# A change to a kernel

A Trainium2 kernel in raw Bass. Each change is traced through the code before it is run; then its result is given, and at the end why.

## The inputs

From the reference program:

~~~python
kernel_name = 'mk_conv_seq_d2_conv_nchw256_r2_a24d8c'
~~~

The reference program's inputs, by name, type and shape:

~~~text
x: float32 [8, 128, 32, 32]
L0_conv_theta_w: float32 [128, 128]
L0_conv_theta_b: float32 [128]
L0_conv_phi_w: float32 [128, 128]
L0_conv_phi_b: float32 [128]
L0_conv_g_w: float32 [128, 128]
L0_conv_g_b: float32 [128]
L0_conv_wz_w: float32 [128, 128]
L0_conv_wz_b: float32 [128]
L0_conv_w: float32 []
L1_conv_Wq: float32 [16, 128]
L1_conv_bq: float32 [16]
L1_conv_Wk: float32 [16, 128]
L1_conv_bk: float32 [16]
L1_conv_Wv: float32 [128, 128]
L1_conv_bv: float32 [128]
L1_conv_gamma: float32 []
L1_conv_Wf: float32 [128, 256]
L1_conv_bf: float32 [128]
~~~

## The kernel

This version passes the check below. Parts that the changes do not touch are left out, as marked.

~~~python
from contextlib import ExitStack
import concourse.bass as bass
from concourse import mybir
B, C, N, CK = 8, 128, 1024, 16
P = 128
HALF = N // 2
TPB = HALF // P
KT = N // P
CPB = 4
ROW = 32
KROWS = 3 * ROW
BLOCKS = []
# ... lines 13 to 22 stand in the diff
PERIOD = 16
LOOP_FROM, LOOP_TRIPS = 20, 5
LOOP_TO = LOOP_FROM + PERIOD * LOOP_TRIPS
LAST_STEP = UNITS + 4
def block_index(layer, b, h):
    return BLOCKS.index((layer, b, h))
def _schedule():
# ... lines 30 to 100 stand in the diff
for _k in range(LAST_STEP):
    for _g in SCHEDULE[_k][0] + SCHEDULE[_k][1]:
# ... lines 103 to 110 stand in the diff
LOAD_X = {0: 1, 6: 2, **{LOOP_FROM + PERIOD * (i - 2) + 7: i + 1 for i in range(2, B - 1)}}
W_THETA, W_PHI, W_G, W_Z, W_F2, W_F1, W_V, W_Q = range(0, 8 * P, P)
W_K = W_Q + CK
W_COLS = 7 * P + 2 * CK
SPLIT_COLS = 5 * P
def build(nc, x, weights_t, columns, qk_bias, g_bias, gates, out):
    f32, f32r = mybir.dt.float32, mybir.dt.float32r
    ALU, ACT, AX = mybir.AluOpType, mybir.ActivationFunctionType, mybir.AxisListType
    with ExitStack() as ctx:
        def sb(name, shape, dt=f32):
            return ctx.enter_context(nc.sbuf_tensor(name, shape, dt))
# ... lines 122 to 138 stand in the diff
        keep = sb("keep", [P, 2])
        ident = sb("ident", [P, P])
        ones = sb("ones", [P, P])
        ones_r = sb("ones_r", [P, P], f32r)
        zero = sb("zero", [P, 1])
        warm = sb("warm", [P, 1])
        x_raw = sb("x_raw", [P, N])
        x_hi = sb("x_hi", [P, N], f32r)
        x_lo = sb("x_lo", [P, N], f32r)
        x_keep_0 = sb("x_keep_0", [P, N])
        x_keep = sb("x_keep", [P, N])
        theta_hi = sb("theta_hi", [P, N], f32r)
        theta_lo = sb("theta_lo", [P, N], f32r)
        phi_hi = sb("phi_hi", [P, N], f32r)
        phi_lo = sb("phi_lo", [P, N], f32r)
        proj_full = sb("proj_full", [P, 2, HALF])
        g_full = sb("g_full", [P, HALF])
        g_hi = sb("g_hi", [P, N], f32r)
        g_lo = sb("g_lo", [P, N], f32r)
        v_full = sb("v_full", [P, HALF])
        v_hi = sb("v_hi", [P, N], f32r)
        v_lo = sb("v_lo", [P, N], f32r)
        q_op = sb("q_op", [KROWS, N], f32r)
        k_op = sb("k_op", [KROWS, N], f32r)
        probs = sb("probs", [P, 2, N])
        pt_hi = sb("pt_hi", [P, 2, KT, HALF], f32r)
        pt_lo = sb("pt_lo", [P, 2, KT, HALF], f32r)
        neg_max = sb("neg_max", [P, 4])
        row_sum = sb("row_sum", [P, 4, TPB])
        r_inv = sb("r_inv", [P, 4, TPB])
        r_hi = sb("r_hi", [P, TPB], f32r)
        r_lo = sb("r_lo", [P, TPB])
        diag_hi = sb("diag_hi", [P, HALF], f32r)
        diag_lo = sb("diag_lo", [P, HALF], f32r)
        r_rows = sb("r_rows", [P, HALF])
        ut = sb("ut", [P, 2, HALF])
        y_full = sb("y_full", [P, HALF])
        y_hi = sb("y_hi", [P, HALF], f32r)
        y_lo = sb("y_lo", [P, HALF], f32r)
        z_full = sb("z_full", [P, HALF])
        z_hi = sb("z_hi", [P, N], f32r)
        z_lo = sb("z_lo", [P, N], f32r)
        f_part = sb("f_part", [P, N])
        o_sb = sb("o_sb", [P, N])
        def theta_of(b):
            return (v_hi, v_lo) if b == 0 else (theta_hi, theta_lo)
# ... lines 185 to 195 stand in the diff
        misc = ctx.enter_context(nc.psum_tensor("misc", [P, HALF], f32))
        weights_loaded = sem("weights_loaded")
        rest_loaded = sem("rest_loaded")
        small_loaded = sem("small_loaded")
        x_loaded = sem("x_loaded")
        ident_ready = sem("ident_ready")
        consts_ready = sem("consts_ready")
# ... lines 203 to 206 left out
        wqk_split = sem("wqk_split")
        setup_done = sem("setup_done")
        wv_split = sem("wv_split")
# ... lines 210 to 216 left out
        pt_lo_ready = sem("pt_lo_ready")
# ... lines 218 to 220 left out
        misc_ready = sem("misc_ready")
        misc_drained = sem("misc_drained")
        op_hi_ready = sem("op_hi_ready")
        proj_split = sem("proj_split")
        first_ready = sem("first_ready")
        first_hi = sem("first_hi")
        x_first = [sem("x_first_0"), sem("x_first_1")]
        x_first_hi = sem("x_first_hi")
# ... lines 229 to 234 stand in the diff
        z_split = sem("z_split")
        out_ready = sem("out_ready")
        stored = [sem("stored_0"), sem("stored_1")]
        def units(k, it):
            return k + 1 + PERIOD * it
        def banks(k, bank, it):
            return 2 * k + bank + 1 + 2 * PERIOD * it
        def blocks(gb, it):
            return gb + 1 + (PERIOD // TPB) * it
        def chunks(gb, c, it):
            return CPB * gb + c + 1 + PERIOD * it
        def groups(group, it):
            n = ORDER[group]
            if not isinstance(it, int) and n < LOOP_GROUPS:
                kind, b, h = group
                n = max(n, ORDER[kind, b + 1, h] - GROUPS_PER_PERIOD)
            return n + 1 + GROUPS_PER_PERIOD * it
        def halves(b, h, it, each=1):
            return each * (2 * b + h + 1) + 2 * each * it
        def ops(kind, b, h, it):
            before = [g for g in ORDER if g[0] in ("q", "k") and ORDER[g] <= ORDER[(kind, b, h)]]
            return len(before) + 4 * it
        def projection(kind, b, h, it):
            return 8 * b + 4 * (kind == "phi") + 2 * h + 2 + 8 * it
        def out_count(gb, it):
            return sum(1 for n in range(gb + 1) if BLOCKS[n][0] == 1) + 2 * it
        def cols(h):
            return slice(h * HALF, (h + 1) * HALF)
        def f(ap):
            return ap.bitcast(f32)
        def steps(engine, emit):
            for k in range(LOOP_FROM):
                emit(k, 0)
            with engine.Fori(0, LOOP_TRIPS) as it:
                for k in range(LOOP_FROM, LOOP_FROM + PERIOD):
                    emit(k, it)
            for k in range(LOOP_TO, LAST_STEP):
                emit(k, 0)
        def slot(gb):
            layer, _, h = BLOCKS[gb]
            return 2 * layer + h
        def last_of_slot(gb):
            layer, b, h = BLOCKS[gb]
            return block_index(layer, b - 1, h) if b else gb - PERIOD // TPB
# ... lines 279 to 284 stand in the diff
        block = ctx.enter_context(nc.Block())
        @block.sync
# ... lines 287 to 296 stand in the diff
                    sp.wait_ge(x_kept, b + it)
                    sp.dma_start(x_raw[:, :], x[b + it]).then_inc(x_loaded, 16)
                gb = drained_block(k)
                if gb is not None and BLOCKS[gb][0] == 1:
                    _, b, h = BLOCKS[gb]
                    sp.wait_ge(out_ready, out_count(gb, it))
                    sp.dma_start(out[b + it, :, cols(h)], o_sb[:, cols(h)]).then_inc(stored[h], 16)
            steps(sp, emit)
            for h in range(2):
                sp.wait_ge(stored[h], 16 * B)
        @block.tensor
        def _(pe):
            def three(dst, hi_l, lo_l, hi_r, lo_r):
                nc.tensor.matmul(dst, hi_l, hi_r, start=True, stop=False)
                nc.tensor.matmul(dst, hi_l, lo_r, start=False, stop=False)
                return nc.tensor.matmul(dst, lo_l, hi_r, start=False, stop=True)
            def unit_scores(k, it):
                layer, b, h = BLOCKS[k // TPB]
# ... lines 315 to 325 stand in the diff
                        (t_hi, t_lo), (p_hi, p_lo) = theta_of(b), phi_of(b)
                        last = three(dst, t_hi[:, queries], t_lo[:, queries], p_hi[:, cols(half)], p_lo[:, cols(half)])
                    else:
                        q0 = h * HALF + t * P
                        last = nc.tensor.matmul(dst, q_of(b)[0:KROWS, q0:q0 + P], k_of(b)[0:KROWS, cols(half)],
                                                start=True, stop=True)
                last.then_inc(scores_ready, 1)
            def unit_transposes(k, it):
                pe.wait_ge(probs_ready, units(k, it))
                for bank in range(2):
                    if k >= 1:
                        pe.wait_ge(pt_lo_ready, banks(k - 1, bank, it))
                    for n in range(4 * bank, 4 * bank + 4):
                        last = nc.tensor.transpose(trans[:, n * P:(n + 1) * P], probs[:, k % 2, n * P:(n + 1) * P],
                                                   ident[:, :])
                    last.then_inc(trans_ready, 1)
# ... lines 342 to 358 stand in the diff
                if ORDER[group]:
                    pe.wait_ge(misc_drained, ORDER[group] + GROUPS_PER_PERIOD * it)
                if kind in ("theta", "phi"):
                    w0 = W_THETA if kind == "theta" else W_PHI
                    pe.wait_ge(x_split, 2 * (b + 1) + 2 * it)
                    last = three(misc[:, :], w_hi[:, w0:w0 + P], w_lo[:, w0:w0 + P], x_hi[:, cols(h)], x_lo[:, cols(h)])
# ... lines 365 to 377 stand in the diff
                        last = nc.tensor.transpose(misc[:, n * P:(n + 1) * P], ut[:, h, n * P:(n + 1) * P], ident[:, :])
                elif kind == "z":
                    pe.wait_ge(y_split, halves(b, h, it, 2))
                    last = three(misc[:, :], w_hi[:, W_Z:W_Z + P], w_lo[:, W_Z:W_Z + P], y_hi[:, :], y_lo[:, :])
                elif kind in ("q", "k"):
                    i = 0 if kind == "q" else 1
                    pe.wait_ge(z_split, halves(b, h, it, 2))
                    last = three(misc[0:KROWS, :], wqk_hi[:, i, :], wqk_lo[:, i, :], z_hi[:, cols(h)], z_lo[:, cols(h)])
                elif kind == "f":
                    last = three(misc[:, :], w_hi[:, W_F2:W_F2 + P], w_lo[:, W_F2:W_F2 + P],
                                 z_hi[:, cols(h)], z_lo[:, cols(h)])
                elif kind == "r":
                    pe.wait_ge(diag_ready, 2 * out_count(block_index(1, b, h), it))
# ... lines 391 to 399 stand in the diff
            for h in range(2):
                pe.wait_ge(x_split, h + 1)
                for i, w0 in enumerate((W_THETA, W_PHI)):
                    three(scores[:, i, cols(h)], w_hi[:, w0:w0 + P], w_lo[:, w0:w0 + P],
                          x_hi[:, cols(h)], x_lo[:, cols(h)]).then_inc(first_ready, 1)
            def emit(k, it):
                if 0 <= k < UNITS:
                    unit_scores(k, it)
# ... lines 408 to 416 stand in the diff
                    small(group, it)
                for gb in range(len(BLOCKS)):
                    for c in range(CPB):
                        if VALUE_STEPS[gb][c] == k:
                            value_chunk(gb, c, it)
                for group in after:
                    small(group, it)
                if 0 <= k - 1 < UNITS:
                    unit_transposes(k - 1, it)
            steps(pe, emit)
# ... lines 427 to 433 stand in the diff
                act.wait_ge(x_first[h], 16)
                nc.scalar.activation(x_hi[:, cols(h)], x_raw[:, cols(h)], ACT.Copy).then_inc(x_first_hi, 1)
            act.wait_ge(small_loaded, 64)
            for n, (h, i) in enumerate(((0, 0), (0, 1), (1, 0), (1, 1))):
                act.wait_ge(first_ready, n + 1)
                hi, _ = theta_of(0) if i == 0 else phi_of(0)
                nc.scalar.activation(hi[:, cols(h)], scores[:, i, cols(h)], ACT.Identity,
                                     bias=col[:, i:i + 1]).then_inc(first_hi, 1)
            def unit_exp(k, it):
                gb, t = divmod(k, TPB)
                act.wait_ge(max_ready, units(k, it))
                if k >= 2:
                    act.wait_ge(trans_ready, banks(k - 2, 1, it))
                if t == 0 and gb >= 5:
                    act.wait_ge(r_inv_ready, blocks(last_of_slot(gb), it))
                nc.scalar.activation(probs[:, k % 2, :], scores[:, k % 2, :], ACT.Exp, bias=neg_max[:, k % 4:k % 4 + 1],
                                     accum_out=row_sum[:, slot(gb), t:t + 1]).then_inc(probs_ready, 1)
            def unit_hi(k, it):
                gb, t = divmod(k, TPB)
                for bank in range(2):
                    act.wait_ge(trans_ready, banks(k, bank, it))
                    if t == 0 and bank == 0 and gb >= 2:
                        act.wait_ge(pv_done, chunks(gb - 2, CPB - 1, it))
                    nc.scalar.activation(pt_hi[:, gb % 2, 4 * bank:4 * bank + 4, t * P:(t + 1) * P],
                                         trans[:, cols(bank)].rearrange("p (n q) -> p n q", n=4),
# ... lines 459 to 467 stand in the diff
                        act.wait_ge(proj_split, projection(kind, b, h, it) - 4)
                    nc.scalar.activation(proj_full[:, h, :], misc[:, :], ACT.Identity,
                                         bias=col[:, c:c + 1]).then_inc(misc_drained, 1)
                elif kind in ("q", "k"):
                    dst, c = (q_of(b), 0) if kind == "q" else (k_of(b), 1)
# ... lines 473 to 482 stand in the diff
                act.wait_ge(x_split, 2 * b + 2 + 2 * it)
                if b >= 2:
                    act.wait_ge(misc_drained, groups(("z", b - 1, 1), it))
                dst = x_keep_0 if b == 0 else x_keep
                nc.scalar.activation(dst[:, :], x_raw[:, :], ACT.Identity, scale=keep[:, 0:1],
                                     bias=keep[:, 1:2]).then_inc(x_kept, 1)
            def emit(k, it):
                gb = drained_block(k)
                if gb is not None and BLOCKS[gb][0] == 0:
                    _, b, h = BLOCKS[gb]
                    act.wait_ge(pv_done, chunks(gb, CPB - 1, it))
                    if b > 0:
                        act.wait_ge(misc_ready, groups(("y", b - 1, h), it))
                    nc.scalar.activation(ut[:, h, :], accum[:, :], ACT.Copy).then_inc(accum_drained, 1)
                if 0 <= k - 2 < UNITS:
                    unit_hi(k - 2, it)
                if 0 <= k - 1 < UNITS:
                    unit_exp(k - 1, it)
                for group in SCHEDULE[k][0] + SCHEDULE[k][1]:
                    small(group, it)
# ... lines 503 to 508 left out
        def _(dve):
            nc.vector.memset(ones[:, :], 1.0).then_inc(consts_ready, 1)
            nc.vector.memset(ones_r[:, :].bitcast(f32), 1.0).then_inc(consts_ready, 1)
            nc.vector.memset(wqk[:, :, :, :], 0.0).then_inc(wqk_made, 1)
            dve.wait_ge(weights_loaded, 16)
            nc.vector.tensor_copy(w_hi[:, 0:2 * P], w_all[:, 0:2 * P]).then_inc(w_split, 1)
            dve.wait_ge(w_split, 1)
            nc.vector.tensor_tensor(w_lo[:, 0:2 * P], w_all[:, 0:2 * P], f(w_hi[:, 0:2 * P]),
                                    ALU.subtract).then_inc(w_split, 1)
            for h in range(2):
                dve.wait_ge(x_first_hi, h + 1)
                nc.vector.tensor_tensor(x_lo[:, cols(h)], x_raw[:, cols(h)], f(x_hi[:, cols(h)]),
                                        ALU.subtract).then_inc(x_split, 1)
            dve.wait_ge(small_loaded, 64)
            for n, (h, i) in enumerate(((0, 0), (0, 1), (1, 0), (1, 1))):
                dve.wait_ge(first_hi, n + 1)
                hi, lo = theta_of(0) if i == 0 else phi_of(0)
                nc.vector.scalar_tensor_tensor(lo[:, cols(h)], scores[:, i, cols(h)], col[:, i:i + 1], f(hi[:, cols(h)]),
                                               ALU.add, ALU.subtract).then_inc(proj_split, 2)
# ... lines 528 to 534 stand in the diff
                    for n in range(3):
                        nc.vector.tensor_scalar(wqk[:, i, n, 0:CK], w_all[:, w0:w0 + CK], scale, None,
                                                ALU.mult).then_inc(wqk_made, 1)
                dve.wait_ge(wqk_made, 7)
                flat = wqk[:, :, :, :].rearrange("p i n c -> p i (n c)")
                nc.vector.tensor_copy(wqk_hi[:, :, :], flat).then_inc(wqk_split, 1)
                dve.wait_ge(wqk_split, 1)
                nc.vector.tensor_tensor(wqk_lo[:, :, :], flat, f(wqk_hi[:, :, :]), ALU.subtract).then_inc(wqk_split, 1)
# ... lines 543 to 548 left out
            def unit_lo(k, it):
                gb, t = divmod(k, TPB)
                for bank in range(2):
                    dve.wait_ge(pt_hi_ready, banks(k, bank, it))
                    if t == 0 and bank == 0 and gb >= 2:
                        dve.wait_ge(pv_done, chunks(gb - 2, CPB - 1, it))
                    at = (slice(None), gb % 2, slice(4 * bank, 4 * bank + 4), slice(t * P, (t + 1) * P))
                    nc.vector.tensor_tensor(pt_lo[at], trans[:, cols(bank)].rearrange("p (n q) -> p n q", n=4),
                                            f(pt_hi[at]), ALU.subtract).then_inc(pt_lo_ready, 1)
            def small(group, it):
                kind, b, h = group
                if kind in ("theta", "phi", "f", "r"):
                    return
                if kind in ("q", "k"):
                    dve.wait_ge(op_hi_ready, ops(kind, b, h, it))
                    dst, c, r0 = (q_of(b), 0, ROW) if kind == "q" else (k_of(b), 1, 2 * ROW)
                    rows = slice(r0, r0 + ROW)
                    nc.vector.scalar_tensor_tensor(dst[rows, cols(h)], misc[rows, :], qk_b[rows, c:c + 1],
                                                   f(dst[rows, cols(h)]), ALU.add,
                                                   ALU.subtract).then_inc(misc_drained, 1)
                    return
# ... lines 570 to 583 stand in the diff
                    gb = block_index(0, b, h)
                    dve.wait_ge(r_inv_ready, blocks(gb, it))
                    nc.vector.tensor_tensor(y_full[:, :].rearrange("p (n c) -> p n c", n=4), four,
                                            r_inv[:, slot(gb), :].unsqueeze(2).broadcast_to([P, 4, P]),
                                            ALU.mult).then_inc(misc_drained, 1)
                elif kind == "z":
                    if 2 * b + h:
                        dve.wait_ge(z_split, halves(b, h, it, 2) - 2)
                    dve.wait_ge(x_kept, b + 1 + it)
                    keep_of = x_keep_0 if b == 0 else x_keep
# ... lines 594 to 607 stand in the diff
                    _, b, h = BLOCKS[gb]
                    dve.wait_ge(pv_done, chunks(gb, CPB - 1, it))
                    dve.wait_ge(misc_drained, groups(("r", b, h), it))
                    if b > 0:
                        dve.wait_ge(stored[h], 16 * b + 16 * it)
                    nc.vector.tensor_tensor(o_sb[:, cols(h)], accum[:, :], r_rows[:, :],
# ... lines 614 to 620 stand in the diff
                    dve.wait_ge(probs_ready, units(TPB * gb + TPB - 1, it))
# ... lines 622 to 630 stand in the diff
                for group in SCHEDULE[k][1]:
                    small(group, it)
            steps(dve, emit)
        @block.gpsimd
        def _(pool):
            nc.gpsimd.memset(zero[:, :], 0.0).then_inc(zero_ready, 1)
            nc.gpsimd.memset(ident[:, :], 0.0).then_inc(ident_ready, 1)
            pool.wait_ge(zero_ready, 1)
            def round_to(hi, full):
# ... lines 640 to 646 stand in the diff
            def parts(full, hi, lo, done, count):
                round_to(hi, full).then_inc(done, 1)
                pool.wait_ge(done, count - 1)
                nc.gpsimd.tensor_tensor(lo, full, f(hi), ALU.subtract).then_inc(done, 1)
            def small(group, it):
# ... lines 652 to 657 stand in the diff
                    parts(proj_full[:, h, :], hi[:, cols(h)], lo[:, cols(h)], proj_split, projection(kind, b, h, it))
                    return
                if kind == "g":
                    if b > 0:
# ... lines 662 to 668 stand in the diff
                    parts(v_full[:, :], hi[:, cols(h)], lo[:, cols(h)], v_split, halves(b, h, it, 2))
                elif kind == "y":
                    if 2 * b + h:
                        last = ("z", b, 0) if h else ("z", b - 1, 1)
                        pool.wait_ge(misc_ready, groups(last, it))
# ... lines 674 to 680 stand in the diff
                if k in SPLIT_X:
                    split_x(SPLIT_X[k], it)
                gb = summed_block(k - 1)
                if gb is not None and BLOCKS[gb][0] == 1:
                    _, b, h = BLOCKS[gb]
                    n = out_count(gb, 0)
                    pool.wait_ge(r_inv_ready, blocks(gb, it))
                    if n > 1 or not isinstance(it, int):
                        last = ORDER["r", b, 0] if h else ORDER["r", b - 1, 1] if b else ORDER["r", b, 1] - GROUPS_PER_PERIOD
                        pool.wait_ge(misc_ready, last + 1 + GROUPS_PER_PERIOD * it)
                    round_to(r_hi[:, :], r_inv[:, slot(gb), :]).then_inc(r_split, 1)
                    pool.wait_ge(r_split, 2 * n - 1 + 4 * it)
                    nc.gpsimd.tensor_tensor(r_lo[:, :], r_inv[:, slot(gb), :], f(r_hi[:, :]), ALU.subtract).then_inc(r_split, 1)
                    pool.wait_ge(r_split, 2 * n + 4 * it)
                    eye = ident[:, :].unsqueeze(1).broadcast_to([P, TPB, P])
                    for diag, r in ((diag_hi, f(r_hi[:, :])), (diag_lo, r_lo[:, :])):
                        nc.gpsimd.tensor_tensor(diag[:, :].rearrange("p (n q) -> p n q", n=TPB), eye,
                                                r.unsqueeze(2).broadcast_to([P, TPB, P]), ALU.mult).then_inc(diag_ready, 1)
                for group in SCHEDULE[k][0] + SCHEDULE[k][1]:
                    small(group, it)
# ... lines 701 to 703 left out
            rest = slice(2 * P, SPLIT_COLS)
            pool.wait_ge(rest_loaded, 16)
            nc.gpsimd.tensor_copy(w_hi[:, rest], w_all[:, rest]).then_inc(rest_split, 1)
            pool.wait_ge(rest_split, 1)
            nc.gpsimd.tensor_tensor(w_lo[:, rest], w_all[:, rest], f(w_hi[:, rest]), ALU.subtract).then_inc(rest_split, 1)
            pool.wait_ge(small_loaded, 64)
            nc.gpsimd.tensor_scalar(keep[:, 0:1], gate[:, 0:1], -1.0, 1.0, ALU.mult, ALU.add).then_inc(keep_made, 1)
            nc.gpsimd.tensor_tensor(keep[:, 1:2], gate[:, 0:1], col[:, 2:3], ALU.mult).then_inc(keep_made, 1)
            steps(pool, emit)
def kernel(x, L0_conv_theta_w, L0_conv_theta_b, L0_conv_phi_w, L0_conv_phi_b, L0_conv_g_w, L0_conv_g_b,
# ... lines 714 to 725 left out
    arrays = {
        "x": np.ascontiguousarray(a(x).reshape(B, C, N)),
        "weights_t": np.ascontiguousarray(np.concatenate(
# ... lines 729 to 743 left out
~~~

## The check

Each version is built for the chip and then run in the instruction-level simulator with its race detector on. The run must end, and the outputs must be finite and agree with the reference within bounds. A version can fail by a data race, a semaphore race, a deadlock, NaN or inf, wrong values, a read of memory that it has not written, or a refusal by the build. The simulator fills memory that was never written with NaN and refuses most reads of bytes that still belong to an earlier tile.

## Change 1, to the kernel above

~~~diff
--- before.py
+++ after.py
@@ -13,10 +13,9 @@
 for _i in range(B + 2):
     if _i < B:
         BLOCKS.append((0, _i, 0))
-    if 0 <= _i - 2:
-        BLOCKS.append((1, _i - 2, 1))
-    if _i < B:
-        BLOCKS.append((0, _i, 1))
+    _between = [(1, _i - 2, 1)] if 0 <= _i - 2 else []
+    _second = [(0, _i, 1)] if _i < B else []
+    BLOCKS += _second + _between if _i == B - 1 else _between + _second
     if 0 <= _i - 1 < B:
         BLOCKS.append((1, _i - 1, 0))
 UNITS = TPB * len(BLOCKS)
@@ -30,71 +29,92 @@
     at = {k: ([], []) for k in range(LAST_STEP)}
     def put(k, when, *groups):
         at[k][when].extend(groups)
-    put(0, 0, ("g", 0, 0))
-    put(1, 0, ("g", 0, 1))
-    put(2, 0, ("setup", 0, 0))
+    put(0, 1, ("g", 0, 0), ("g", 0, 1))
+    put(1, 1, ("g", 0, 2), ("g", 0, 3))
     put(4, 1, ("theta", 1, 0))
     put(5, 1, ("theta", 1, 1))
     put(6, 1, ("phi", 1, 0))
     put(7, 0, ("phi", 1, 1))
     put(8, 0, ("y", 0, 0))
-    put(9, 0, ("z", 0, 0))
-    put(12, 0, ("g", 1, 0))
-    put(12, 1, ("y", 0, 1))
-    put(13, 0, ("g", 1, 1))
-    put(13, 1, ("z", 0, 1))
-    put(14, 0, ("k", 0, 0))
-    put(14, 1, ("k", 0, 1))
-    put(15, 0, ("q", 0, 0))
-    put(15, 1, ("f", 0, 0))
-    put(16, 0, ("q", 0, 1))
+    put(9, 1, ("z", 0, 0))
+    put(10, 0, ("setup", 0, 0))
+    put(10, 1, ("k", 0, 0))
+    put(11, 0, ("q", 0, 0))
+    put(11, 1, ("g", 1, 0))
+    put(12, 0, ("y", 0, 1))
+    put(12, 1, ("g", 1, 1))
+    put(13, 0, ("g", 1, 2))
+    put(13, 1, ("g", 1, 3))
+    put(14, 0, ("z", 0, 1))
+    put(14, 1, ("v", 0, 0))
+    put(15, 0, ("v", 0, 1))
+    put(15, 1, ("k", 0, 1))
+    put(16, 0, ("f", 0, 0))
     put(16, 1, ("theta", 2, 0))
     put(17, 0, ("theta", 2, 1))
     put(17, 1, ("phi", 2, 0))
-    put(18, 0, ("f", 0, 1))
-    put(18, 1, ("phi", 2, 1))
-    put(19, 0, ("v", 0, 0))
-    put(19, 1, ("v", 0, 1))
+    put(18, 0, ("phi", 2, 1))
+    put(18, 1, ("q", 0, 1))
+    put(19, 0, ("v", 0, 2))
+    put(19, 1, ("v", 0, 3))
     for i in range(2, B):
         k = LOOP_FROM + PERIOD * (i - 2)
         put(k, 0, ("y", i - 1, 0))
+        put(k, 1, ("f", i - 2, 1))
         put(k + 1, 1, ("z", i - 1, 0))
         put(k + 2, 0, ("g", i, 0))
         put(k + 2, 1, ("y", i - 1, 1))
-        put(k + 3, 1, ("g", i, 1))
+        put(k + 3, 0, ("g", i, 1))
+        put(k + 3, 1, ("g", i, 2))
+        put(k + 4, 0, ("g", i, 3))
         put(k + 4, 1, ("z", i - 1, 1))
         put(k + 5, 0, ("r", i - 2, 0))
+        if i == B - 1:
+            continue
         put(k + 6, 0, ("q", i - 1, 0))
         put(k + 7, 0, ("f", i - 1, 0))
         put(k + 7, 1, ("k", i - 1, 0))
         put(k + 8, 1, ("k", i - 1, 1))
         put(k + 9, 1, ("q", i - 1, 1))
         put(k + 10, 1, ("r", i - 2, 1))
-        if i + 1 < B:
-            put(k + 11, 1, ("theta", i + 1, 0))
-            put(k + 12, 1, ("theta", i + 1, 1))
-            put(k + 13, 0, ("phi", i + 1, 0))
-            put(k + 13, 1, ("phi", i + 1, 1))
-        put(k + 14, 1, ("v", i - 1, 0))
-        put(k + 15, 0, ("f", i - 1, 1))
-        put(k + 15, 1, ("v", i - 1, 1))
-    t = LOOP_FROM + PERIOD * (B - 2)
-    put(t - 1, 1, ("y", B - 1, 0))
-    put(t, 0, ("z", B - 1, 0))
-    put(t, 1, ("y", B - 1, 1))
-    put(t + 1, 0, ("k", B - 1, 0))
-    put(t + 1, 1, ("z", B - 1, 1))
-    put(t + 2, 0, ("q", B - 1, 0))
-    put(t + 2, 1, ("k", B - 1, 1))
-    put(t + 3, 0, ("r", B - 2, 0))
-    put(t + 3, 1, ("q", B - 1, 1))
-    put(t + 4, 0, ("v", B - 1, 0))
-    put(t + 4, 1, ("v", B - 1, 1))
-    put(t + 5, 1, ("f", B - 1, 0))
-    put(t + 6, 1, ("r", B - 2, 1))
-    put(t + 9, 0, ("f", B - 1, 1))
-    put(t + 11, 0, ("r", B - 1, 0))
-    put(t + 14, 1, ("r", B - 1, 1))
+        put(k + 11, 1, ("theta", i + 1, 0))
+        put(k + 12, 1, ("theta", i + 1, 1))
+        put(k + 13, 0, ("phi", i + 1, 0))
+        put(k + 13, 1, ("phi", i + 1, 1))
+        put(k + 14, 0, ("v", i - 1, 0))
+        put(k + 14, 1, ("v", i - 1, 1))
+        put(k + 15, 0, ("v", i - 1, 2))
+        put(k + 15, 1, ("v", i - 1, 3))
+    t = LOOP_FROM + PERIOD * (B - 3)
+    put(t + 7, 0, ("q", B - 2, 0))
+    put(t + 7, 1, ("k", B - 2, 0))
+    put(t + 8, 0, ("k", B - 2, 1))
+    put(t + 8, 1, ("v", B - 2, 0))
+    put(t + 9, 0, ("v", B - 2, 1))
+    put(t + 9, 1, ("v", B - 2, 2))
+    put(t + 10, 0, ("y", B - 1, 0))
+    put(t + 10, 1, ("v", B - 2, 3))
+    put(t + 11, 0, ("f", B - 2, 0))
+    put(t + 11, 1, ("z", B - 1, 0))
+    put(t + 12, 0, ("q", B - 2, 1))
+    put(t + 12, 1, ("f", B - 2, 1))
+    put(t + 13, 0, ("k", B - 1, 0))
+    put(t + 13, 1, ("q", B - 1, 0))
+    put(t + 14, 0, ("y", B - 1, 1))
+    put(t + 14, 1, ("r", B - 3, 1))
+    put(t + 15, 0, ("v", B - 1, 0))
+    put(t + 15, 1, ("z", B - 1, 1))
+    put(t + 16, 0, ("v", B - 1, 1))
+    put(t + 16, 1, ("f", B - 1, 0))
+    put(t + 17, 0, ("k", B - 1, 1))
+    put(t + 17, 1, ("q", B - 1, 1))
+    put(t + 18, 0, ("v", B - 1, 2))
+    put(t + 18, 1, ("v", B - 1, 3))
+    put(t + 19, 0, ("f", B - 1, 1))
+    put(t + 19, 1, ("r", B - 2, 0))
+    put(t + 23, 1, ("r", B - 2, 1))
+    put(t + 27, 1, ("r", B - 1, 0))
+    put(t + 30, 1, ("r", B - 1, 1))
     return at
 SCHEDULE = _schedule()
 ORDER = {}
@@ -103,8 +123,7 @@
         ORDER[_g] = len(ORDER)
 LOOP_GROUPS = sum(len(SCHEDULE[k][0] + SCHEDULE[k][1]) for k in range(LOOP_FROM))
 GROUPS_PER_PERIOD = sum(len(SCHEDULE[k][0] + SCHEDULE[k][1]) for k in range(LOOP_FROM, LOOP_FROM + PERIOD))
-HURRIED = {0: (6, 6, 7, 7), 1: (10, 10, 11, 11), 27: (114, 114, 115, 115), 28: (118, 118, 119, 119),
-           29: (122, 122, 123, 123), 30: (126, 126, 127, 127), 31: (130, 130, 130, 130)}
+HURRIED = {0: (6, 6, 7, 7), 1: (10, 10, 11, 11), 30: (126, 126, 127, 127), 31: (128, 128, 130, 131)}
 VALUE_STEPS = [HURRIED.get(gb, tuple(TPB * gb + 6 + c for c in range(CPB))) for gb in range(len(BLOCKS))]
 SPLIT_X = {2: 1, 15: 2, **{LOOP_FROM + PERIOD * (i - 2) + 9: i + 1 for i in range(2, B - 1)}}
 KEEP_X = {0: 0, 5: 1, **{LOOP_FROM + PERIOD * (i - 2) + 6: i for i in range(2, B)}}
@@ -122,17 +141,15 @@
         def sem(name):
             return ctx.enter_context(nc.semaphore(name))
         w_all = sb("w_all", [P, W_COLS])
-        w_hi = sb("w_hi", [P, SPLIT_COLS], f32r)
-        w_lo = sb("w_lo", [P, SPLIT_COLS], f32r)
+        w_parts = sb("w_parts", [P, 2, SPLIT_COLS], f32r)
+        w_hi, w_lo = w_parts[:, 0, :], w_parts[:, 1, :]
         wqk = sb("wqk", [P, 2, 3, ROW])
         wqk_hi = sb("wqk_hi", [P, 2, KROWS], f32r)
         wqk_lo = sb("wqk_lo", [P, 2, KROWS], f32r)
         wv = sb("wv", [P, P])
-        wv_hi = sb("wv_hi", [P, P], f32r)
-        wv_lo = sb("wv_lo", [P, P], f32r)
-        v_bias = sb("v_bias", [P, P])
+        wv_parts = sb("wv_parts", [P, 2, P], f32r)
+        f_bias = sb("f_bias", [P, 1])
         g_bias_rows = sb("g_bias_rows", [P, P])
-        bv_cols = sb("bv_cols", [P, P])
         col = sb("col", [P, 5])
         qk_b = sb("qk_b", [P, 2])
         gate = sb("gate", [P, 2])
@@ -185,11 +202,13 @@
         def phi_of(b):
             return (z_hi, z_lo) if b == 0 else (phi_hi, phi_lo)
         def q_of(b):
-            return theta_hi if b == B - 1 else q_op
+            return {B - 2: theta_lo, B - 1: theta_hi}.get(b, q_op)
         def k_of(b):
-            return phi_hi if b == B - 1 else k_op
+            return {B - 2: phi_lo, B - 1: phi_hi}.get(b, k_op)
         def v_of(b):
-            return (g_hi, g_lo) if b == B - 1 else (v_hi, v_lo)
+            return {B - 2: (x_hi, x_lo), B - 1: (g_hi, g_lo)}.get(b, (v_hi, v_lo))
+        def f_of(b):
+            return x_keep_0 if b == B - 2 else f_part
         scores = ctx.enter_context(nc.psum_tensor("scores", [P, 2, N], f32))
         trans = ctx.enter_context(nc.psum_tensor("trans", [P, N], f32))
         accum = ctx.enter_context(nc.psum_tensor("accum", [P, HALF], f32))
@@ -229,6 +248,8 @@
         r_split = sem("r_split")
         keep_made = sem("keep_made")
         diag_ready = sem("diag_ready")
+        g_biased = sem("g_biased")
+        v_copied = sem("v_copied")
         g_split = sem("g_split")
         v_split = sem("v_split")
         y_split = sem("y_split")
@@ -279,6 +300,10 @@
         def drained_block(k):
             ended = [gb for gb in range(len(BLOCKS)) if VALUE_STEPS[gb][-1] == k - 1]
             return ended[0] if ended else None
+        def value_quarter(kind, quarter):
+            full = (g_full if kind == "g" else v_full)[:, :].rearrange("p (q n c) -> p q n c", q=2, n=2)
+            main, cross = (misc[:, :].rearrange("p (n s c) -> p n s c", n=2, s=2)[:, :, s, :] for s in (0, 1))
+            return full[:, quarter % 2, :, :], main, cross
         def summed_block(k):
             gb, off = divmod(k - 5, TPB)
             return gb if off == 0 and 0 <= gb < len(BLOCKS) else None
@@ -287,10 +312,7 @@
         def _(sp):
             for h in range(2):
                 sp.dma_start(x_raw[:, cols(h)], x[0, :, cols(h)]).then_inc(x_first[h], 16)
-            sp.dma_start(col[:, :], columns).then_inc(small_loaded, 16)
-            sp.dma_start(qk_b[:, :], qk_bias).then_inc(small_loaded, 16)
-            sp.dma_start(gate[:, :], gates.partition_broadcast(P)).then_inc(small_loaded, 16)
-            sp.dma_start(g_bias_rows[:, :], g_bias.partition_broadcast(P)).then_inc(small_loaded, 16)
+            sp.dma_start(w_all[:, 2 * P:W_COLS], weights_t[:, 2 * P:W_COLS]).then_inc(rest_loaded, 16)
             def emit(k, it):
                 if k in LOAD_X:
                     b = LOAD_X[k]
@@ -315,11 +337,16 @@
                 t = k % TPB
                 if k >= 2:
                     pe.wait_ge(probs_ready, units(k - 2, it))
-                if t == 0 and layer == 0:
+                if k == 0:
+                    pe.wait_ge(proj_split, 6)
+                elif t == 0 and layer == 0:
                     pe.wait_ge(proj_split, projection("phi", b, 1, it))
                 if t == 0 and layer == 1:
-                    pe.wait_ge(misc_drained, groups(("q", b, 0) if h == 0 else ("q", b, 1), it))
+                    ops = [("q", b, h)] + [("k", b, 0), ("k", b, 1)]
+                    pe.wait_ge(misc_drained, groups(max(ops, key=ORDER.get), it))
                 for half in range(2):
+                    if k == 0 and half == 1:
+                        pe.wait_ge(proj_split, 8)
                     dst = scores[:, k % 2, cols(half)]
                     if layer == 0:
                         queries = slice(TPB * h + t, N, KT)
@@ -342,17 +369,26 @@
             def value_chunk(gb, c, it):
                 layer, b, h = BLOCKS[gb]
                 hi, lo = (g_hi, g_lo) if layer == 0 else v_of(b)
+                last_block = gb == len(BLOCKS) - 1
                 if c == 0:
-                    pe.wait_ge(pt_lo_ready, banks(TPB * gb + TPB - 1, 1, it))
+                    if not last_block:
+                        pe.wait_ge(pt_lo_ready, banks(TPB * gb + TPB - 1, 1, it))
                     pe.wait_ge(g_split if layer == 0 else v_split, halves(b, 1, it, 2))
                     if gb:
                         pe.wait_ge(accum_drained, blocks(gb - 1, it))
-                for n in range(2 * c, 2 * c + 2):
+                tiles, queries = range(2 * c, 2 * c + 2), slice(0, HALF)
+                if last_block:
+                    pair, part = divmod(c, 2)
+                    if part == 0:
+                        pe.wait_ge(pt_lo_ready, banks(TPB * gb + 2 * pair + 1, 1, it))
+                    tiles, queries = range(4 * part, 4 * part + 4), slice(pair * 2 * P, (pair + 1) * 2 * P)
+                dst = accum[:, queries]
+                for n in tiles:
                     tile = slice(n * P, (n + 1) * P)
-                    p_hi, p_lo = pt_hi[:, gb % 2, n, :], pt_lo[:, gb % 2, n, :]
-                    nc.tensor.matmul(accum[:, :], hi[:, tile], p_hi, start=(n == 0), stop=False)
-                    nc.tensor.matmul(accum[:, :], hi[:, tile], p_lo, start=False, stop=False)
-                    last = nc.tensor.matmul(accum[:, :], lo[:, tile], p_hi, start=False, stop=(n == KT - 1))
+                    p_hi, p_lo = pt_hi[:, gb % 2, n, queries], pt_lo[:, gb % 2, n, queries]
+                    nc.tensor.matmul(dst, hi[:, tile], p_hi, start=(n == 0), stop=False)
+                    nc.tensor.matmul(dst, hi[:, tile], p_lo, start=False, stop=False)
+                    last = nc.tensor.matmul(dst, lo[:, tile], p_hi, start=False, stop=(n == KT - 1))
                 last.then_inc(pv_done, 1)
             def small(group, it):
                 kind, b, h = group
@@ -365,13 +401,15 @@
                 elif kind in ("g", "v"):
                     if kind == "g":
                         pe.wait_ge(x_split, 2 * (b + 1) + 2 * it)
-                        m_hi, m_lo, r_h, r_l = x_hi, x_lo, w_hi[:, W_G:W_G + P], w_lo[:, W_G:W_G + P]
+                        m_hi, m_lo, w = x_hi, x_lo, w_parts[:, :, W_G:W_G + P]
                     else:
-                        pe.wait_ge(z_split, halves(b, h, it, 2))
-                        m_hi, m_lo, r_h, r_l = z_hi, z_lo, wv_hi[:, :], wv_lo[:, :]
-                    for n in range(4):
-                        tile = slice(h * HALF + n * P, h * HALF + (n + 1) * P)
-                        last = three(misc[:, n * P:(n + 1) * P], m_hi[:, tile], m_lo[:, tile], r_h, r_l)
+                        pe.wait_ge(z_split, halves(b, h // 2, it, 2))
+                        m_hi, m_lo, w = z_hi, z_lo, wv_parts[:, :, :]
+                    for n in range(2):
+                        tile = slice((2 * h + n) * P, (2 * h + n + 1) * P)
+                        c0 = 2 * n * P
+                        nc.tensor.matmul(misc[:, c0:c0 + 2 * P], m_hi[:, tile], w, start=True, stop=False)
+                        last = nc.tensor.matmul(misc[:, c0:c0 + P], m_lo[:, tile], w[:, 0, :], start=False, stop=True)
                 elif kind == "y":
                     pe.wait_ge(accum_drained, blocks(block_index(0, b, h), it))
                     for n in range(4):
@@ -391,9 +429,9 @@
                     nc.tensor.matmul(misc[:, :], ones_r[:, :], diag_hi[:, :], start=True, stop=False)
                     last = nc.tensor.matmul(misc[:, :], ones_r[:, :], diag_lo[:, :], start=False, stop=True)
                 else:
-                    pe.wait_ge(consts_ready, 4)
+                    pe.wait_ge(consts_ready, 3)
                     nc.tensor.matmul(misc[:, 0:P], w_all[:, W_V:W_V + P], w_all[:, W_F1:W_F1 + P], start=True, stop=True)
-                    last = nc.tensor.matmul(misc[:, P:2 * P], bv_cols[:, :], w_all[:, W_F1:W_F1 + P],
+                    last = nc.tensor.matmul(misc[:, P:P + 1], w_all[:, W_F1:W_F1 + P], col[:, 3:4],
                                             start=True, stop=True)
                 last.then_inc(misc_ready, 1)
             pe.wait_ge(w_split, 2)
@@ -408,9 +446,9 @@
                 if k == 0:
                     pe.wait_ge(rest_split, 2)
                     pe.wait_ge(ident_ready, 2)
+                if k == 10:
+                    pe.wait_ge(wqk_split, 2)
                 if k == 14:
-                    pe.wait_ge(wqk_split, 2)
-                if k == 19:
                     pe.wait_ge(wv_split, 2)
                 before, after = SCHEDULE[k]
                 for group in before:
@@ -427,7 +465,10 @@
         @block.scalar
         def _(act):
             act.dma_start(w_all[:, 0:2 * P], weights_t[:, 0:2 * P]).then_inc(weights_loaded, 16)
-            act.dma_start(w_all[:, 2 * P:W_COLS], weights_t[:, 2 * P:W_COLS]).then_inc(rest_loaded, 16)
+            act.dma_start(col[:, :], columns).then_inc(small_loaded, 16)
+            act.dma_start(qk_b[:, :], qk_bias).then_inc(small_loaded, 16)
+            act.dma_start(gate[:, :], gates.partition_broadcast(P)).then_inc(small_loaded, 16)
+            act.dma_start(g_bias_rows[:, :], g_bias.partition_broadcast(P)).then_inc(small_loaded, 16)
             act.wait_ge(consts_ready, 1)
             nc.scalar.activation(warm[:, :], ones[:, 0:1], ACT.Exp)
             for h in range(2):
@@ -459,9 +500,15 @@
                                          ACT.Copy).then_inc(pt_hi_ready, 1)
             def small(group, it):
                 kind, b, h = group
-                if kind not in ("theta", "phi", "q", "k", "f", "r"):
+                if kind not in ("theta", "phi", "v", "q", "k", "f", "r"):
                     return
                 act.wait_ge(misc_ready, groups(group, it))
+                if kind == "v":
+                    quarter, main, _ = value_quarter(kind, h)
+                    if 2 * b + h // 2 and h % 2 == 0:
+                        act.wait_ge(v_split, halves(b, h // 2, it, 2) - 2)
+                    nc.scalar.activation(quarter, main, ACT.Copy).then_inc(v_copied, 1)
+                    return
                 if kind in ("theta", "phi"):
                     c = 0 if kind == "theta" else 1
                     if projection(kind, b, h, 0) > 4:
@@ -473,10 +520,13 @@
                     nc.scalar.activation(dst[0:KROWS, cols(h)], misc[0:KROWS, :], ACT.Identity,
                                          bias=qk_b[0:KROWS, c:c + 1]).then_inc(op_hi_ready, 1)
                 elif kind == "f":
-                    if b > 0:
-                        act.wait_ge(out_ready, out_count(block_index(1, b - 1, h), it))
-                    nc.scalar.activation(f_part[:, cols(h)], misc[:, :], ACT.Identity,
-                                         bias=col[:, 4:5]).then_inc(misc_drained, 1)
+                    if b > 0 and b != B - 2:
+                        last = (1, b - 2 if b == B - 1 else b - 1, h)
+                        act.wait_ge(out_ready, out_count(block_index(*last), it))
+                    if (b, h) == (0, 0):
+                        act.wait_ge(setup_done, 1)
+                    nc.scalar.activation(f_of(b)[:, cols(h)], misc[:, :], ACT.Identity,
+                                         bias=f_bias[:, :]).then_inc(misc_drained, 1)
                 else:
                     nc.scalar.activation(r_rows[:, :], misc[:, :], ACT.Copy).then_inc(misc_drained, 1)
             def keep_x(b, it):
@@ -528,7 +578,6 @@
             def late_setup():
                 dve.wait_ge(rest_loaded, 16)
                 dve.wait_ge(consts_ready, 2)
-                nc.vector.tensor_scalar(bv_cols[:, :], ones[:, :], col[:, 3:4], None, ALU.mult).then_inc(consts_ready, 1)
                 nc.vector.tensor_scalar(qk_b[:, 0:1], qk_b[:, 0:1], CK ** -0.5, None, ALU.mult).then_inc(consts_ready, 1)
                 dve.wait_ge(wqk_made, 1)
                 for i, (w0, scale) in enumerate(((W_Q, CK ** -0.5), (W_K, 1.0))):
@@ -570,14 +619,16 @@
                 dve.wait_ge(misc_ready, groups(group, it))
                 four = misc[:, :].rearrange("p (n c) -> p n c", n=4)
                 if kind in ("g", "v"):
-                    full, bias, split = (g_full, g_bias_rows, g_split) if kind == "g" else (v_full, v_bias, v_split)
-                    if 2 * b + h:
-                        dve.wait_ge(split, halves(b, h, it, 2) - 2)
-                    if kind == "v" and (b, h) == (0, 0):
-                        dve.wait_ge(setup_done, 1)
-                    nc.vector.tensor_tensor(full[:, :].rearrange("p (n c) -> p n c", n=4), four,
-                                            bias[:, :].unsqueeze(1).broadcast_to([P, 4, P]),
-                                            ALU.add).then_inc(misc_drained, 1)
+                    quarter, main, cross = value_quarter(kind, h)
+                    if kind == "g":
+                        if 2 * b + h // 2 and h % 2 == 0:
+                            dve.wait_ge(g_split, halves(b, h // 2, it, 2) - 2)
+                        nc.vector.tensor_tensor(quarter, main, g_bias_rows[:, :].unsqueeze(1).broadcast_to([P, 2, P]),
+                                                ALU.add).then_inc(g_biased, 1)
+                        dve.wait_ge(g_biased, 4 * b + h + 1 + 4 * it)
+                    else:
+                        dve.wait_ge(v_copied, 4 * b + h + 1 + 4 * it)
+                    nc.vector.tensor_tensor(quarter, cross, quarter, ALU.add).then_inc(misc_drained, 1)
                 elif kind == "y":
                     if 2 * b + h:
                         dve.wait_ge(y_split, halves(b, h, it, 2) - 2)
@@ -594,14 +645,14 @@
                     nc.vector.scalar_tensor_tensor(z_full[:, :], misc[:, :], gate[:, 0:1], keep_of[:, cols(h)],
                                                    ALU.mult, ALU.add).then_inc(misc_drained, 1)
                 else:
-                    nc.vector.tensor_scalar(v_bias[:, :], misc[:, P:2 * P], gate[:, 1:2], None,
-                                            ALU.mult).then_inc(setup_done, 1)
+                    nc.vector.scalar_tensor_tensor(f_bias[:, :], misc[:, P:P + 1], gate[:, 1:2], col[:, 4:5],
+                                                   ALU.mult, ALU.add).then_inc(setup_done, 1)
                     nc.vector.tensor_scalar(wv[:, :], misc[:, 0:P], gate[:, 1:2], None,
                                             ALU.mult).then_inc(misc_drained, 1)
                     dve.wait_ge(misc_drained, groups(group, it))
-                    nc.vector.tensor_copy(wv_hi[:, :], wv[:, :]).then_inc(wv_split, 1)
+                    nc.vector.tensor_copy(wv_parts[:, 0, :], wv[:, :]).then_inc(wv_split, 1)
                     dve.wait_ge(wv_split, 1)
-                    nc.vector.tensor_tensor(wv_lo[:, :], wv[:, :], f(wv_hi[:, :]), ALU.subtract).then_inc(wv_split, 1)
+                    nc.vector.tensor_tensor(wv_parts[:, 1, :], wv[:, :], f(wv_parts[:, 0, :]), ALU.subtract).then_inc(wv_split, 1)
             def emit(k, it):
                 gb = drained_block(k)
                 if gb is not None and BLOCKS[gb][0] == 1:
@@ -614,7 +665,7 @@
                                             ALU.mult).then_inc(accum_drained, 1)
                     dve.wait_ge(accum_drained, blocks(gb, it))
                     dve.wait_ge(misc_drained, groups(("f", b, h), it))
-                    nc.vector.tensor_tensor(o_sb[:, cols(h)], o_sb[:, cols(h)], f_part[:, cols(h)],
+                    nc.vector.tensor_tensor(o_sb[:, cols(h)], o_sb[:, cols(h)], f_of(b)[:, cols(h)],
                                             ALU.add).then_inc(out_ready, 1)
                 gb = summed_block(k)
                 if gb is not None:
@@ -622,9 +673,9 @@
                     nc.vector.reciprocal(r_inv[:, slot(gb), :], row_sum[:, slot(gb), :]).then_inc(r_inv_ready, 1)
                 if 0 <= k - 2 < UNITS:
                     unit_lo(k - 2, it)
-                for n, group in enumerate(SCHEDULE[k][0]):
-                    if group[0] == "setup":
-                        late_setup()
+                if k == 2:
+                    late_setup()
+                for group in SCHEDULE[k][0]:
                     small(group, it)
                 if 0 <= k < UNITS:
                     unit_max(k, it)
@@ -640,7 +691,7 @@
                 return nc.gpsimd.tensor_tensor(hi, full, zero[:, :].broadcast_to([P, full.shape[1]]), ALU.add)
             def split_x(b, it):
                 pool.wait_ge(x_loaded, 16 * b + 16 * it)
-                pool.wait_ge(misc_ready, groups(("g", b - 1, 1), it))
+                pool.wait_ge(misc_ready, groups(("g", b - 1, 3), it))
                 round_to(x_hi[:, :], x_raw[:, :]).then_inc(x_split, 1)
                 pool.wait_ge(x_split, 2 * b + 1 + 2 * it)
                 nc.gpsimd.tensor_tensor(x_lo[:, :], x_raw[:, :], f(x_hi[:, :]), ALU.subtract).then_inc(x_split, 1)
@@ -652,6 +703,10 @@
                 kind, b, h = group
                 if kind not in ("theta", "phi", "g", "v", "y", "z"):
                     return
+                if kind in ("g", "v"):
+                    if h % 2 == 0:
+                        return
+                    h = h // 2
                 pool.wait_ge(misc_drained, groups(group, it))
                 if kind in ("theta", "phi"):
                     hi, lo = (theta_hi, theta_lo) if kind == "theta" else (phi_hi, phi_lo)
@@ -662,7 +717,7 @@
                         pool.wait_ge(pv_done, chunks(block_index(0, b - 1, 1), CPB - 1, it))
                     parts(g_full[:, :], g_hi[:, cols(h)], g_lo[:, cols(h)], g_split, halves(b, h, it, 2))
                 elif kind == "v":
-                    if b > 0:
+                    if b > 0 and b != B - 2:
                         last = (0, b, 1) if b == B - 1 else (1, b - 1, 1)
                         pool.wait_ge(pv_done, chunks(block_index(*last), CPB - 1, it))
                     hi, lo = v_of(b)
@@ -674,7 +729,7 @@
                     parts(y_full[:, :], y_hi[:, :], y_lo[:, :], y_split, halves(b, h, it, 2))
                 else:
                     if b > 0:
-                        last = ("f", b - 1, 1) if h else ("v", b - 1, 0)
+                        last = ("f", b - 1, 1) if h else ("v", b - 1, 1)
                         pool.wait_ge(misc_ready, groups(last, it))
                     parts(z_full[:, :], z_hi[:, cols(h)], z_lo[:, cols(h)], z_split, halves(b, h, it, 2))
             def emit(k, it):
~~~

### Trace

1. The hunks in order.
- BLOCKS: for `_i == B - 1`, (0,7,1) now comes before (1,5,1).
- `_schedule`: g and v become four quarters each, setup moves to step 10, and the tail is rewritten up to `t + 30`.
- HURRIED: new chunk steps; block 31 gets `(128, 128, 130, 131)`.
- SBUF: `w_parts`, `wv_parts` and `f_bias` replace separate hi/lo tensors, `v_bias` and `bv_cols`.
- `q_of`/`k_of`/`v_of`/`f_of`: batch 6 borrows theta_lo, phi_lo, x_hi/x_lo and x_keep_0.
- Semaphores `g_biased` and `v_copied`; helper `value_quarter` on misc.
- DMAs: the rest of the weights goes to SP, the small loads to ACT.
- PE: first-score waits, last-block value chunks, quarter matmuls, the setup matmul.
- ACT: v copy, f bias. DVE: quarter adds, setup, `late_setup` at k 2. Pool: splits on odd quarters.

2. Block numbering. i=0 gives 2 blocks, i=1 gives 3, and i=2..6 give 4 each, so i=7 starts at 25. Then 25=(0,7,0), 26=(0,7,1), 27=(1,5,1), 28=(1,6,0), 29=(1,6,1), 30=(1,7,0), 31=(1,7,1). `len(BLOCKS)` is 32 and UNITS is 4*32 = 128. `LAST_STEP = UNITS + 4` is untouched and equals 132. LOOP_TO is 20 + 16*5 = 100.

3. First scores. DVE adds 2 to `proj_split` in the order theta h0, phi h0, theta h1, phi h1. Unit 0 queries stride over all N, so both theta halves are needed: value 6 covers them and phi h0. The second half waits for 8, which covers phi h1. Closed by `pe.wait_ge(proj_split, 8)`.

4. Quarter matmuls. `misc[:, c0:c0 + 2 * P]` takes hi times [w_hi, w_lo] with start=True, 256 fp32 columns. Then `misc[:, c0:c0 + P]` adds lo times w_hi. For n=1 the start at column 256 clears the bits of the bank: does that lose n=0's sums? The Trainium skill's PSUM page says that `first_mm` clears bits and not data, and n=0 has no further matmul. The sums survive.

5. Draining quarters. g: DVE writes main plus bias to the quarter, waits `g_biased` at 4b+h+1, then adds cross. v: ACT copies main, and DVE waits `v_copied` at the same count before adding cross. misc is released only by the second add. Each `vector` add has one PSUM input, main or cross. The even quarter of each half waits for the previous split before reusing g_full or v_full; Pool splits after the odd quarter's `misc_drained`. The counts agree: 4 increments per batch, +4 per trip.

6. Setup. `consts_ready` now has ones, ones_r and qk_b, three increments, matching `pe.wait_ge(consts_ready, 3)`. `misc[:, P:P + 1]` is W_F1^T times col 3, and DVE forms `f_bias` from it. ACT's first f waits `setup_done` at 1. `wv_split` is awaited at PE step 14, where v(0,0) first runs, and `wqk_split` at step 10 before k(0,0). DVE reaches `late_setup` at k 2 and drains the setup group at step 10, so neither wait is circular.

7. Borrowed buffers. q(6,0) is at step 107. The last reader of theta_lo is the score matmul of unit 107 (block 26), which PE issues before that group in the same emit. ACT writes theta_lo after the group's `misc_ready`, and the TensorE page says that matmuls complete in program order. x_hi is rewritten after v(6,1) at step 109, while g(7,3) at step 104 was its last reader. f(7,1) at step 119 needs the drain of block 27, whose chunks end at 117 and which drains at 118. No cycle there.

8. r groups in the tail. Block 31's sums are taken at k=129 (`k - 5` = 124), Pool makes the diagonals at k=130, and r(7,1) sits at step 130. Block 30's r_rows user drains at 128. In order.

9. Last-block value chunks. c=0,1 cover queries 0..255, c=2,3 queries 256..511; each pair starts at n=0 and stops at n=7. Pair 0 waits for unit 125's pt_lo, which DVE writes at step 127. Pair 1 waits for unit 127, written at step 129, and its first chunk is at step 130. Pair 0 is finished when pair 1's start clears the bits. The arithmetic closes.

10. Is block 31 drained after its last chunk? The chunk c=3 is emitted at step 131. The drain is found by `VALUE_STEPS[gb][-1] == k - 1`, so it needs k = 132. The tail loop is `for k in range(LOOP_TO, LAST_STEP)`, that is 100..131. Step 132 is emitted on no engine. With the old `31: (130, 130, 130, 130)` the drain was at k = 131, the last step, so the old numbers fitted exactly.

11. What follows. DVE's emit never forms `o_sb` for (1,7,1), and `out_ready` stops at 15. SP's emit uses the same `drained_block(k)`, so it never issues the store of `out[7, :, cols(1)]`. Stores on `stored[1]` come from blocks (1,b,1) for b=0..6, seven DMAs at 16 each: 112. After `steps(sp, emit)` SP executes `sp.wait_ge(stored[h], 16 * B)` for h=1, needing 128. No printed line adds the missing 16.

12. Could something else supply it? `stored[h]` is incremented only at the store line shown, and DVE only waits on it. The left-out stretches cover, among other things, semaphore declarations, `unit_max` and engine endings rather than the SP block, whose tail is printed. h=0 does reach 128: block 30 ends at HURRIED step 127 and drains at 128.

13. Ranking. The certain fault, on every schedule, is SP waiting for a 128 that stays at 112. The earlier places traced (bank bits, quarter hand-off, borrowed buffers) closed, and no race or refusal was found before it. The forecast is a hang at the end of the kernel, with the last half of batch 7 never stored.

Verdict before the run: it deadlocks (chance of passing: 3 in 100).

### Result

The version deadlocked.

~~~text
DeadlockException: Deadlock detected!
simulate(): machine quiescent with 5 timeline(s) still parked — deadlock:
  The program has branches, so an instruction said to be still to come may never run.
  Core 0: SP is stuck at I-4492 (UnconditionalBranch, just after kernel.py:325): stored_1 (Sem144) is 112 and must be >= 128. Everything found on this core that adds to it has run; SP I-99 (DMACopy, kernel.py:325) is the last in program order.
  Core 0: PE is stuck at I-4500 (EventSemaphore, just after kernel.py:391): barrier_Pool_Activation_PE_DVE_SP_release (Sem97) is 0 and must be >= 1. PL I-4507 (EventSemaphore) would add 4, but comes 1 instruction after I-4506, where PL is stuck.
  Core 0: PL is stuck at I-4506 (EventSemaphore, just after kernel.py:752): barrier_Pool_Activation_PE_DVE_SP_gather (Sem96) is 3 and must be >= 4. SP I-4503 (Drain, just after kernel.py:325) would add 1, but comes 1 instruction after I-4492, where SP is stuck.
  Core 0: ACT is stuck at I-4498 (EventSemaphore, just after kernel.py:531): barrier_Pool_Activation_PE_DVE_SP_release (Sem97) is 0 and must be >= 1. PL I-4507 (EventSemaphore) would add 4, but comes 1 instruction after I-4506, where PL is stuck.
  Core 0: DVE is stuck at I-4502 (EventSemaphore, just after kernel.py:605): barrier_Pool_Activation_PE_DVE_SP_release (Sem97) is 0 and must be >= 1. PL I-4507 (EventSemaphore) would add 4, but comes 1 instruction after I-4506, where PL is stuck.
~~~

## Trying a fix

Steps 10 and 11 found this fault. The message shows `stored_1` at 112 where SP needs 128: the store for block 31 needs step 132, which `LAST_STEP` excludes. The other four engines wait at the closing barrier behind SP. A repair must emit step 132 on every engine; extending the range keeps the change's new chunk placement.

~~~diff
--- before.py
+++ after.py
@@ -23,5 +23,5 @@
 LOOP_FROM, LOOP_TRIPS = 20, 5
 LOOP_TO = LOOP_FROM + PERIOD * LOOP_TRIPS
-LAST_STEP = UNITS + 4
+LAST_STEP = UNITS + 5
 def block_index(layer, b, h):
     return BLOCKS.index((layer, b, h))
~~~

Step 132 now makes DVE form the last half of batch 7 and SP store it, so `stored_1` reaches 128. `SCHEDULE` is sized by the same constant and gains an empty entry. No score, transpose or exp unit falls on step 132. In the tail, chunk 0 of each following block orders the reuse of `r_rows` after the previous drain. The remaining risk is a wrong value or a race that the missing store hid, or a left-out line tied to the old length. Chance of passing: 88 in 100.

The patched version passed the check.

The run confirms that emitting step 132 lets block 31 drain and store and the final wait end, and that no race or wrong value lay hidden behind it in the simulator; the patched version was not run on a chip. The patch cures the fault, adds no wait, and keeps every chunk step of the change. It costs only one more emitted step. The sentence that a repair must emit step 132 on every engine was too strong: in the printed code only DVE (the drain) and SP (the store) have work on that step, and moving the last chunk of block 31 back to step 130 would also bring its drain inside the old range, at the price of the new placement.

## Why change 1 failed

The rule is the code's own: a block is drained one step after its last chunk, and `range(LOOP_TO, LAST_STEP)` has to include that step. Before the change, `31: (130, 130, 130, 130)` put the drain on step 131, the last one emitted. A chip would hang too: no printed line supplies the missing increment, and the Trainium skill's page on debugging hangs lists unsatisfiable semaphore waits as a cause (not run on a chip).

The trace in hindsight. Step 10 decided it, by comparing k = 132 with the loop's last step 131; step 11 carried it to 112 against 128, the message's numbers. The result settles the doubt of step 12, whether another line supplies the missing 16: everything found that adds to `stored_1` had run. Step 12's account of what the left-out stretches hold was a guess. The closings of steps 3 to 9 are consistent with the pass of the patched version, which leaves those lines unchanged; that settles nothing about the chip. The trace named no second fault.

To carry over. When a change moves the last chunk of the last block in a step schedule, check that the drain and store derived from it still fall inside the emit loop's range, and that the final wait count matches the stores actually emitted.
